# A change to a kernel

A Trainium2 kernel in raw Bass. Each change is traced through the code before it is run; then its result is given, and at the end why.

## The inputs

From the reference program:

~~~python
kernel_name = 'mk_adaln_d1_jaxref_r4_e992a8'
~~~

The reference program's inputs, by name, type and shape:

~~~text
L0_attn_x: float32 [2, 2048, 256]
L0_attn_Wq: float32 [256, 256]
L0_attn_bq: float32 [256]
L0_attn_Wk: float32 [256, 256]
L0_attn_bk: float32 [256]
L0_attn_Wv: float32 [256, 256]
L0_attn_bv: float32 [256]
L0_attn_Wo: float32 [256, 256]
L0_attn_bo: float32 [256]
L0_ffn_norm_gamma: float32 [256]
L0_ffn_slot_norm_gamma: float32 [256]
L0_ffn_slot_embeds: float32 [8, 128, 256]
L0_ffn_w1: float32 [8, 256, 1024]
L0_ffn_b1: float32 [8, 1024]
L0_ffn_w2: float32 [8, 1024, 256]
L0_ffn_b2: float32 [8, 256]
L0_c: float32 [2, 256]
L0_wmod: float32 [256, 1536]
~~~

## The kernel

This version passes the check below. Parts that the changes do not touch are left out, as marked.

~~~python
from contextlib import ExitStack
import concourse.bass as bass
from concourse import mybir
F32 = mybir.dt.float32
BF16 = mybir.dt.bfloat16
FP16 = mybir.dt.float16
I32 = mybir.dt.int32
U32 = mybir.dt.uint32
ALU = mybir.AluOpType
ACT = mybir.ActivationFunctionType
AX = mybir.AxisListType
P = 128
# ... lines 13 to 15 left out
class Count:
    def __init__(self, base=0):
        self.base, self.n = base, 0
    def next(self):
        self.n += 1
        return self.base + self.n
# ... lines 22 to 24 left out
    def take(self, shape, dtype=F32):
        size = 1
        for s in shape:
            size *= s
        words = size if dtype in (F32, I32, U32) else (size + 1) // 2
        ap = self.whole[:, self.at:self.at + words]
        self.at += words
        assert self.at <= self.whole.shape[1], "area is full"
        if dtype != F32:
            ap = ap.bitcast(dtype)
        names = "abcd"[:len(shape)]
        sizes = dict(zip(names[1:], shape[1:]))
        return ap.rearrange(f"p ({' '.join(names)}) -> p {' '.join(names)}", **sizes) if len(shape) > 1 else ap
def row0(ap, i):
    names = "xyz"[:len(ap.shape) - 2]
    inner = " ".join(names)
    return ap[bass.ds(i, 1)].rearrange(f"o p {inner} -> (o p) {inner}")
def row(ap, i):
    names = "xyz"[:len(ap.shape) - 2]
    inner = " ".join(names)
    return ap[:, bass.ds(i, 1)].rearrange(f"p o {inner} -> p (o {names[0]}) {' '.join(names[1:])}")
def adaln_block(nc, x, Wq, bq, Wk, bk, Wv, bv, Wo, bo, gamma, slot_gamma, slot_embeds,
                w1, b1, w2, b2, c, wmod, out):
    B, L, D = x.shape
    E, S, _ = slot_embeds.shape
    HID = w1.shape[2]
# ... lines 51 to 53 left out
    M = E * S
    NT = L // P
    DC = D // P
    HC = HID // P
# ... lines 58 to 76 left out
    with ExitStack() as ctx:
        def sb(name, shape, dt=F32):
            return ctx.enter_context(nc.sbuf_tensor(name, shape, dt))
        def sem(name):
            return ctx.enter_context(nc.semaphore(name))
        PS = ctx.enter_context(nc.psum_tensor("psum", [P, 8, 512], F32))
        X = sb("x_res", [P, B, NT, D])
# ... lines 84 to 88 left out
        gamB = sb("gamma_row", [P, D])
        modC = sb("mod_cols", [P, 2, DC, B])
        modR = sb("mod_rows_sb", [P, B, 4, D])
        SNT = sb("slots_T", [P, DC, M])
        b1s = sb("b1_cols", [P, E, HC])
        identF = sb("identF", [P, P])
# ... lines 95 to 101 left out
        idx_rows = sb("idx_rows", [P, 2], BF16)
        stat6 = sb("stat6", [P, NT, 6])
        mv = sb("mean_var", [P, NT, 2])
        rs_v, rs_y, rs_a = sb("rs_v", [P, NT]), sb("rs_y", [P, NT]), sb("rs_a", [P, NT])
        rstd = sb("rstd", [P, NT])
        rms = sb("rms", [P, NT])
        ss = sb("sumsq", [P, NT])
        spars = sb("sparsity", [P, NT, H])
# ... lines 110 to 116 stand in the diff
        QN = a.take([NT, 3, D], BF16)
        OH = a.take([2, NT, UP], BF16)
        LS = Area(big).take([NT, M])
        sqS = Area(big).take([E, D])
        work = sb("work_area", [P, 12160])
# ... lines 122 to 141 left out
        HB = a.take([DC, NG])
# ... lines 143 to 173 left out
        AT = a.take([2, D])
        XS = a.take([2, D])
# ... lines 176 to 196 stand in the diff
        zero_out = sem("zero_out")
        vstep, pstep, astep = sem("vector_step"), sem("pool_step"), sem("scalar_step")
# ... lines 199 to 202 left out
        vector_held, pool_held = sem("vector_held"), sem("pool_held")
# ... lines 204 to 228 left out
        ao_in = [sem(f"ao_in{i}") for i in range(4)]
        aoT_ready, at_ready, wo_ready, x1_done = sem("aoT_ready"), sem("at_ready"), sem("wo_ready"), sem("x1_done")
# ... lines 231 to 239 stand in the diff
        block = ctx.enter_context(nc.Block())
        x_v = x.rearrange("b (t p) d -> b p t d", p=P)
        out_v = out.rearrange("b (t p) d -> b t p d", p=P)
        rowv = lambda v: v.rearrange("(a d) -> a d", a=1).to_broadcast([P, D])
        heads_rows = [h.rearrange("(t p h) d -> t p (h d)", p=P, h=H) for h in heads_out]
        @block.sync
        def _(sp):
# ... lines 247 to 256 left out
            sp.dma_start(b1s[:], b1.rearrange("e (j p) -> p e j", p=P), allow_slow_non_contiguous=True).then_inc(params_in, 16)
            for b in range(B):
                sp.dma_start(X[:, b], x_v[b]).then_inc(x_in[b], 16)
# ... lines 260 to 271 left out
            for b in range(B):
                sp.dma_start(modR[:, b].rearrange("p k d -> p (k d)"),
                             mod_dram[b:b + 1, 2 * D:6 * D].to_broadcast([P, 4 * D])).then_inc(mod_in, 16)
            for b in range(B):
# ... lines 276 to 298 left out
                with sp.Fori(0, PAIRS) as i:
                    for par in range(2):
# ... lines 301 to 303 left out
                        for n in (3, 2, 1):
                            sp.dma_start(KS[par][at:at + n * DH, 0:K1 + HALF], k_parts[b][0:n, bass.ds(h0, DH), 0:K1 + HALF]).then_inc(kq_in[par], 16)
                            at += n * DH
                        at = 0
                        for r, n in ((0, 3), (1, 2), (2, 1)):
                            for k in range(n):
                                sp.dma_start(QS1[par][at:at + DH, :], q_parts[b][r, bass.ds(h0, DH), :]).then_inc(kq_in[par], 16)
# ... lines 311 to 314 left out
                with sp.Fori(0, PAIRS) as i:
                    for par in range(2):
# ... lines 317 to 319 left out
                        for n in (3, 2, 1):
                            sp.dma_start(K2S[par][at:at + n * DH, :], k_parts[b][0:n, bass.ds(h0, DH), K1:KW]).then_inc(k2_in[par], 16)
# ... lines 322 to 324 left out
                sp.wait_ge(k2_used, (b + 1) * H + 2)
                with sp.Fori(0, NT // 4) as i:
# ... lines 327 to 342 stand in the diff
            sp.wait_ge(zero_out, 64)
        @block.gpsimd
        def _(pool):
            g = nc.gpsimd
# ... lines 347 to 352 stand in the diff
            g.memset(idx_rows[:], 1.0)
            g.memset(below[:], 1.0).then_inc(pstep, 1)
            pool.wait_ge(pstep, ps.next())
            g.affine_select(out=identF[:], in_=identF[:], compare_op=ALU.not_equal, fill=1.0, base=0, pattern=[[-1, P]], channel_multiplier=1)
            g.affine_select(out=identB[:], in_=identB[:], compare_op=ALU.not_equal, fill=1.0, base=0, pattern=[[-1, P]], channel_multiplier=1)
            g.affine_select(out=below[:], in_=below[:], compare_op=ALU.is_gt, fill=0.0, base=0, pattern=[[1, P]], channel_multiplier=-1)
            g.affine_select(out=idx_rows[:], in_=idx_rows[:], compare_op=ALU.is_ge, fill=0.0, base=-(TERMS + 3), pattern=[[0, 2]], channel_multiplier=1)
# ... lines 360 to 364 left out
            g.iota(tmpI[:, UP + 2 * NT:UP + 3 * NT], pattern=[[1, H]], base=0, channel_multiplier=0).then_inc(consts_ready, 1)
            for b in range(B):
                K = 8 + 2 * 3 + 4 * 3
                if b == 0:
                    pool.wait_ge(setup_done, 1)
                base = ps.base + ps.n
                with pool.Fori(0, NG // 2) as i:
                    cn = Count(i * K + base)
                    m = u = 0
                    for par in range(2):
                        for side in range(2):
                            for cc in range(DC):
                                pool.wait_ge(part2_ready, b * 16 + i * 8 + (u + 1))
                                pool.sem_inc(pool_held, 1)
                                g.tensor_tensor(SPL[:, m % 5, 2], R1[:, u % 2], SPL[:, m % 5, 1], ALU.subtract).then_inc(pstep, 1)
                                pool.wait_ge(pstep, cn.next())
# ... lines 381 to 384 left out
                                if side and par:
                                    nd = cc + 1
                                    pool.wait_ge(kd_ready, b * 4 + i * 2 + nd)
                                    pool.sem_inc(pool_held, 1)
                                    g.tensor_tensor(SPL[:, m % 5, 1], KD, SPL[:, m % 5, 0], ALU.subtract).then_inc(pstep, 1)
                                    pool.wait_ge(pstep, cn.next())
# ... lines 391 to 414 left out
                ps = Count(base + 2 * K)
# ... lines 416 to 421 left out
                g.tensor_tensor(nmr, nm, NMv[:, :, 0], ALU.subtract).then_inc(pstep, 1)
                pool.wait_ge(pstep, ps.next())
                g.tensor_copy(NMv[:, :, 1], nmr).then_inc(pstep, 1)
                pool.wait_ge(pstep, ps.next())
                g.tensor_tensor(NMv[:, :, 2], nmr, NMv[:, :, 1], ALU.subtract).then_inc(pstep, 1)
                pool.wait_ge(pstep, ps.next())
# ... lines 428 to 435 left out
                def build(i, par, n):
# ... lines 437 to 439 left out
                    pool.sem_inc(pool_held, 1)
                    g.tensor_copy(SK[:, par, :, 5 * DH:6 * DH], QN[:, :, 2, bass.ds(hd, DH)])
                    g.tensor_copy(SK[:, par, :, TERMS:TERMS + 3], NM[:, :, bass.ds(h, 1)].rearrange("p t o r -> p t (o r)")).then_inc(sk_tail_ready, 1)
                    pool.wait_ge(pv_done, b * H + i * 2 + (n + 1))
                    pool.sem_inc(pool_held, 1)
                    g.tensor_copy(Vh[:, par, :, 0:DH + 1], V[:, :, bass.ds(h, 1)].rearrange("p t o r -> p t (o r)")).then_inc(vh_ready, 1)
                def scatter(i, par, n):
                    pool.wait_ge(on_ready, b * H + i * 2 + (n + 1))
                    pool.sem_inc(pool_held, 1)
                    for j in range(CH):
                        w = min(P, U - j * P)
                        g.indirect_dma_start(
                            out=heads_out[b], out_offset=bass.IndirectOffsetOnAxis(ap=IDX[0:w, par, j:j + 1], axis=0),
# ... lines 453 to 456 left out
                with pool.Fori(0, PAIRS - 1) as i:
                    for par in range(2):
                        scatter(i, par, par)
# ... lines 460 to 488 stand in the diff
            act.wait_ge(params_in, 16 * 16)
            s.activation(ce, cT, ACT.Exp, scale=-1.0).then_inc(sil_ready, 1)
            for e in range(E):
                last = s.activation(sqS[:, e], slotN[:, e], ACT.Square, accum_out=ss[:, e:e + 1])
            last.then_inc(ss_ready, 1)
            act.wait_ge(var_ready, 1)
            s.activation(rs_y[:], rs_v[:], ACT.Sqrt).then_inc(sqrt_done, 1)
            for k in range(4):
                act.wait_ge(snT_ready, k + 1)
                s.activation(SNT[:, k // 2, (k % 2) * 512:(k % 2) * 512 + 512], PS[:, 4 + k], ACT.Identity).then_inc(snT_done, 1)
            for b in range(B):
                act.wait_ge(var_ready, 2 + 3 * b)
# ... lines 501 to 507 stand in the diff
                with act.Fori(0, NG // 2) as i:
                    m = u = 0
                    for par in range(2):
                        for cc in range(DC):
# ... lines 512 to 514 left out
                            s.activation(hT[:, par, cc], PS[:, cc], ACT.Identity, bias=modC[:, 0, cc, b:b + 1],
                                         scale=modC[:, 1, cc, b:b + 1],
                                         accum_out=HB[:, cc, bass.ds(i * 2 + par, 1)]).then_inc(hT_ready, 1)
                        for side in range(2):
                            for cc in range(DC):
                                act.wait_ge(qk_ready, b * 16 + i * 8 + (u + 1))
                                act.wait_ge(parts_out[m % 5], b * 64 + i * 32 + 16 * (m // 5))
                                s.activation(SPL[:, m % 5, 0], PS[:, 2 + u % 2], ACT.Identity,
                                             bias=(bqc, bkc)[side][:, cc:cc + 1]).then_inc(part1_ready, 1)
# ... lines 524 to 527 left out
                with act.Fori(0, PAIRS) as i:
                    n = 0
                    for par in range(2):
                        for t in range(NT + 1):
# ... lines 532 to 536 left out
                            else:
                                s.activation(SMN[:, par], PS[:, 2 * (n % 2), 0:NT], ACT.Identity).then_inc(relu_done, 1)
                            n += 1
                def take_queries(i, par, n):
                    act.wait_ge(gathered, b * H + i * 2 + (n + 3))
                    s.activation(QS[0:TERMS + 5, par, 0:U], PS[0:TERMS + 5, 4, 0:U], ACT.Identity).then_inc(qs_ready, 1)
                def exps(i, par, gs):
                    for k in gs:
# ... lines 545 to 548 left out
                        s.activation(PX[:, slot, :, 0:U], PS[:, 2 * (k % 2):2 * (k % 2) + 2, 0:U], ACT.Exp, scale=SCALE).then_inc(p_ready, 1)
# ... lines 550 to 561 left out
                with act.Fori(0, NT // 2) as i:
                    for par in range(2):
                        act.wait_ge(aoT_ready, b * NT + i * 2 + (par + 5))
                        s.activation(AT[:, par], PS[:, par, 0:D], ACT.Identity).then_inc(at_ready, 1)
                act.wait_ge(var_ready, 3 + 3 * b)
                s.activation(rs_y[:], rs_v[:], ACT.Sqrt).then_inc(sqrt_done, 1)
# ... lines 568 to 600 stand in the diff
            vs = Count()
            def refine(n, out_, mult):
                a_, y_, v_ = rs_a[:, 0:n], rs_y[:, 0:n], rs_v[:, 0:n]
                v.reciprocal(a_, y_).then_inc(vstep, 1)
                dve.wait_ge(vstep, vs.next())
                v.tensor_tensor(a_, a_, v_, ALU.mult).then_inc(vstep, 1)
                dve.wait_ge(vstep, vs.next())
                v.tensor_tensor(a_, a_, y_, ALU.add).then_inc(vstep, 1)
                dve.wait_ge(vstep, vs.next())
                v.reciprocal(a_, a_).then_inc(vstep, 1)
                dve.wait_ge(vstep, vs.next())
                v.tensor_scalar(out_, a_, 2.0 * mult, None, ALU.mult).then_inc(vstep, 1)
                dve.wait_ge(vstep, vs.next())
            dve.wait_ge(sil_ready, 1)
            v.tensor_scalar(ce, ce, 1.0, None, ALU.add).then_inc(vstep, 1)
            dve.wait_ge(vstep, vs.next())
            v.reciprocal(ce, ce).then_inc(vstep, 1)
            dve.wait_ge(vstep, vs.next())
            v.tensor_tensor(silT, cT, ce, ALU.mult).then_inc(sil_ready, 1)
# ... lines 620 to 629 left out
            dve.wait_ge(ss_ready, 1)
            v.memset(rs_v[:], 1.0).then_inc(vstep, 1)
            dve.wait_ge(vstep, vs.next())
            v.tensor_scalar(rs_v[:, 0:E], ss[:, 0:E], NORM_MIN * NORM_MIN, None, ALU.max).then_inc(var_ready, 1)
# ... lines 634 to 656 left out
            for b in range(B):
# ... lines 658 to 740 left out
                n0 = vs.base + vs.n
# ... lines 742 to 765 left out
                n0 = vs.base + vs.n
# ... lines 767 to 848 left out
                n0 = vs.base + vs.n
                with dve.Fori(0, NT // 2) as i:
                    for par in range(2):
                        xt = row(X[:, b], i * 2 + par)
                        v.tensor_tensor(xt, xt, boG[:], ALU.add).then_inc(vstep, 1)
                        dve.wait_ge(vstep, i * 2 + (n0 + par + 1))
                        dve.wait_ge(wo_ready, b * NT + i * 2 + (par + 1))
                        v.tensor_tensor(xt, xt, PS[:, 2 + par, 0:D], ALU.add).then_inc(x1_done, 1)
                        dve.wait_ge(x1_done, b * NT + i * 2 + (par + 1))
                        v.bn_stats(row(stat6[:], i * 2 + par), xt)
                vs = Count(n0 + NT)
                v.memset(rs_a[:], 0.0).then_inc(vstep, 1)
                dve.wait_ge(vstep, vs.next())
                for t in range(NT):
                    last = v.bn_aggr(mv[:, t], stat6[:, t])
                last.then_inc(vstep, 1)
                dve.wait_ge(vstep, vs.next())
# ... lines 866 to 915 stand in the diff
        @block.tensor
        def _(pe):
            mm, tr = nc.tensor.matmul, nc.tensor.transpose
# ... lines 919 to 926 left out
            pe.sem_inc(gathered, 2)
# ... lines 928 to 935 stand in the diff
                    last = mm(PS[0:B, k], silT[:, cc], wmods[:, cc, k * 512:(k + 1) * 512], start=(cc == 0), stop=(cc == DC - 1))
            last.then_inc(mod_ready, 1)
            pe.wait_ge(consts_ready, 1)
            mm(PS[:, 3, 0:P], selh[0:H], selh[0:H], start=True, stop=True).then_inc(mod_ready, 1)
            pe.wait_ge(sn_ready, 1)
            for k in range(4):
                for j in range(4):
                    last = tr(PS[:, 4 + k, j * P:(j + 1) * P], slotN[:, (k % 2) * 4 + j, (k // 2) * P:(k // 2 + 1) * P], identF[:])
                last.then_inc(snT_ready, 1)
# ... lines 945 to 951 stand in the diff
                        pe.wait_ge(xhat_ready, b * 4 + i * 2 + (par + 1))
                        pe.wait_ge(hT_ready, b * 8 + i * 4 + par * 2)
                        for cc in range(DC):
                            for j in range(G):
                                last = tr(PS[:, cc, j * P:(j + 1) * P], XH[:, par, j, cc * P:(cc + 1) * P], identF[:])
# ... lines 957 to 1112 left out
                with pe.Fori(0, NT // 4) as i:
                    for h2 in range(2):
# ... lines 1115 to 1124 left out
                        for par in range(2):
# ... lines 1126 to 1130 left out
                                pe.wait_ge(x1_done, b * NT + i * 4 + (j - 1))
                            for cc in range(DC):
# ... lines 1133 to 1201 stand in the diff
_OUTS = [((2, 2048, 256), 'float32')]
def kernel(**inputs):
# ... lines 1204 to 1219 left out
~~~

## The check

Each version is built for the chip and then run in the instruction-level simulator with its race detector on. The run must end, and the outputs must be finite and agree with the reference within bounds. A version can fail by a data race, a semaphore race, a deadlock, NaN or inf, wrong values, a read of memory that it has not written, or a refusal by the build. The simulator fills memory that was never written with NaN and refuses most reads of bytes that still belong to an earlier tile.

## Change 1, to the kernel above

~~~diff
--- before.py
+++ after.py
@@ -110,7 +110,9 @@
         negmax = sb("negmax", [P, NT, H])
         rank = sb("rank", [P, NT, H])
         NM = sb("negmax_parts", [P, NT, H, 3], BF16)
-        XN = sb("xn", [P, NT, D])
+        XN1 = sb("xn", [P, NT, D + 1])
+        XN = XN1[:, :, 0:D]
+        onesF = sb("onesF", [P, P])
         big = sb("big_area", [P, NT * M])
         a = Area(big)
         V = a.take([NT, H, DH + 1])
@@ -176,21 +178,23 @@
         XT = a.take([2, DC, P])
         sq = a.take([D])
         a = Area(work)
-        LC = a.take([NT, P])
-        E1T = a.take([L])
         E1 = a.take([NT, P])
+        SL = a.take([D])
+        SLT = a.take([DC, P])
+        EB = a.take([D])
         W1 = a.take([DC, HID])
         W2 = a.take([HC, D])
         B2 = a.take([D])
-        SL = a.take([D])
-        SLT = a.take([DC, P])
+        MXR = a.take([M])
         HBs = a.take([HC, P])
+        CM = a.take([M])
         a2 = Area(work)
         E2 = a2.take([2, M])
         E2T = a2.take([2, E, P])
         Y = a2.take([2, D])
         EO = sb("expert_out", [P, E, D])
-        cmx, z1, rz1 = (sb(n, [P, 1]) for n in ("cmx", "z1", "rz1"))
+        cmc = sb("slot_max_col", [P, E])
+        rz1 = sb("rz1", [P, 1])
         nrm, z2, rz2 = (sb(n, [P, NT]) for n in ("nrm", "z2", "rz2"))
         params_in, mod_out, mod_in = sem("params_in"), sem("mod_out"), sem("mod_in")
         x_in = [sem(f"x_in{b}") for b in range(B)]
@@ -231,9 +235,11 @@
         xh2_ready, h2_ready, ss_ready = sem("xh2_ready"), sem("h2_ready"), sem("ss_ready")
         xs_ready, xsT_ready, xt_ready, lg_ready, xn_ready = sem("xs_ready"), sem("xsT_ready"), sem("xt_ready"), sem("lg_ready"), sem("xn_ready")
         rowmax_done, lg_copied = sem("rowmax_done"), sem("lg_copied")
-        w_in = sem("w_in")
-        lc_ready, lcT_ready, cm_ready, e1T_ready, e1x_ready, e1_ready = sem("lc_ready"), sem("lcT_ready"), sem("cm_ready"), sem("e1T_ready"), sem("e1x_ready"), sem("e1_ready")
-        sl_ready, sln_ready, slT_ready, slt_ready = sem("sl_ready"), sem("sln_ready"), sem("slT_ready"), sem("slt_ready")
+        w1_in, w2_in = sem("w1_in"), sem("w2_in")
+        cmax_done, cmT_ready, diag_ready, mxb_ready, mxr_ready = (
+            sem("slot_max_done"), sem("slot_max_turned"), sem("slot_max_diag"), sem("slot_max_spread"), sem("slot_max_rows"))
+        shift0_ready, shift1_ready, e1_ready = sem("shift0_ready"), sem("shift1_ready"), sem("e1_ready")
+        slh_ready, sl_ready, sln_ready, slT_ready, slt_ready = sem("sl_half_ready"), sem("sl_ready"), sem("sln_ready"), sem("slT_ready"), sem("slt_ready")
         h_ready, hb_ready, hg_ready, eo_ready, eo_done = sem("h_ready"), sem("hb_ready"), sem("hg_ready"), sem("eo_ready"), sem("eo_done")
         e2_ready, e2x_ready, e2T_ready, y_ready, y_done = sem("e2_ready"), sem("e2x_ready"), sem("e2T_ready"), sem("y_ready"), sem("y_done")
         y_out = [sem(f"y_out{i}") for i in range(2)]
@@ -327,16 +333,16 @@
                     for j in range(4):
                         sp.wait_ge(aoT_ready, b * NT + i * 4 + (j + 1))
                         sp.dma_start(AO[:, j], row0(heads_rows[b], i * 4 + j)).then_inc(ao_in[j], 16)
-                sp.wait_ge(lg_copied, NT * (b + 1))
-                sp.wait_ge(xt_ready, NT * (b + 1))
                 with sp.Fori(0, E) as e:
-                    sp.wait_ge(eo_done, b * E + e + 1)
-                    sp.dma_start(W1, row0(w1.rearrange("e (c p) n -> e p c n", p=P), e)).then_inc(w_in, 16)
-                    sp.dma_start(W2, row0(w2.rearrange("e (j p) n -> e p j n", p=P), e)).then_inc(w_in, 16)
-                    sp.dma_start(B2, b2[bass.ds(e, 1), :].to_broadcast([P, D])).then_inc(w_in, 16)
+                    sp.wait_ge(h_ready, b * E + e)
+                    sp.dma_start(W1, row0(w1.rearrange("e (c p) n -> e p c n", p=P), e)).then_inc(w1_in, 16)
+                    sp.wait_ge(eo_ready, b * E + e)
+                    sp.dma_start(W2, row0(w2.rearrange("e (j p) n -> e p j n", p=P), e)).then_inc(w2_in, 16)
+                    sp.wait_ge(eo_done, b * E + e)
+                    sp.dma_start(B2, b2[bass.ds(e, 1), :].to_broadcast([P, D])).then_inc(w2_in, 16)
                 with sp.Fori(0, NT // 2) as i:
                     for par in range(2):
-                        sp.wait_ge(y_done, b * NT + i * 2 + (par + 1))
+                        sp.wait_ge(y_done, b * NT + i * 2 + (par + 3))
                         sp.dma_start(row0(out_v[b], i * 2 + par), Y[:, par]).then_inc(y_out[par], 16)
             for par in range(2):
                 sp.wait_ge(y_out[par], B * (NT // 2) * 16)
@@ -347,6 +353,8 @@
             ps = Count()
             g.memset(zeros, 0.0).then_inc(zeros_ready, 1)
             g.memset(onesB[:], 1.0)
+            g.memset(onesF[:], 1.0)
+            g.memset(XN1[:, :, D:D + 1], 1.0)
             g.memset(identF[:], 0.0)
             g.memset(identB[:], 0.0)
             g.memset(selh, 0.0)
@@ -460,29 +468,22 @@
                         build(i, par, par + 2)
                 for par in range(2):
                     scatter(PAIRS - 1, par, par)
-                with pool.Fori(0, NT) as t:
-                    pool.wait_ge(xh2_ready, b * NT + t + 1)
-                    pool.sem_inc(pool_held, 1)
-                    g.tensor_tensor(row(XN[:], t), row(XN[:], t), modR[:, b, 2], ALU.mult).then_inc(pstep, 1)
-                    pool.wait_ge(pstep, t * 2 + (ps.base + ps.n + 1))
-                    pool.sem_inc(pool_held, 1)
-                    g.tensor_tensor(row(XN[:], t), row(XN[:], t), modR[:, b, 1], ALU.add).then_inc(pstep, 1)
-                    pool.wait_ge(pstep, t * 2 + (ps.base + ps.n + 2))
-                    pool.sem_inc(h2_ready, 1)
-                ps = Count(ps.base + ps.n + 2 * NT)
                 with pool.Fori(0, NT // 2) as i:
                     for par in range(2):
                         pool.wait_ge(xs_ready, b * NT + i * 2 + (par + 1))
                         pool.sem_inc(pool_held, 1)
-                        g.tensor_copy(row(XN[:], i * 2 + par), XS[:, par]).then_inc(xn_ready, 1)
-                pool.wait_ge(lg_copied, NT * (b + 1))
+                        g.tensor_copy(row(XN, i * 2 + par), XS[:, par]).then_inc(xn_ready, 1)
+                pool.wait_ge(mxr_ready, b + 1)
                 pool.wait_ge(xn_ready, NT * (b + 1))
-                pool.wait_ge(xt_ready, NT * (b + 1))
-                pool.wait_ge(lg_ready, NT * (b + 1))
-                with pool.Fori(0, E) as e:
-                    pool.wait_ge(lcT_ready, b * E + e + 1)
+                def shift1(e, n):
+                    g.tensor_tensor(E1[:, NT // 2:NT], LS[:, NT // 2:NT, bass.ds((e + n) * S, S)],
+                                    MXR[:, bass.ds((e + n) * S, S)].rearrange("p (o s) -> p o s", o=1).to_broadcast([P, NT // 2, S]),
+                                    ALU.subtract).then_inc(shift1_ready, 1)
+                shift1(0, 0)
+                with pool.Fori(0, E - 1) as e:
+                    pool.wait_ge(sl_ready, b * E + e + 1)
                     pool.sem_inc(pool_held, 1)
-                    g.tensor_copy(LC, LS[:, :, bass.ds(e * S, S)]).then_inc(lc_ready, 1)
+                    shift1(e, 1)
         @block.scalar
         def _(act):
             s = nc.scalar
@@ -501,7 +502,7 @@
                 s.activation(rs_y[:], rs_v[:], ACT.Sqrt).then_inc(sqrt_done, 1)
                 act.wait_ge(mod_in, 16 * 6)
                 if b:
-                    act.wait_ge(y_ready, b * NT)
+                    act.wait_ge(y_ready, b * NT + 2)
                     for par in range(2):
                         act.wait_ge(y_out[par], b * (NT // 2) * 16)
                 act.wait_ge(setup_done, 1)
@@ -568,33 +569,56 @@
                 with act.Fori(0, NT) as t:
                     act.wait_ge(h2_ready, b * NT + t + 1)
                     act.wait_ge(ss_ready, b * NT + t + 1)
-                    s.activation(sq, row(XN[:], t), ACT.Square, accum_out=ss[:, bass.ds(t, 1)]).then_inc(ss_ready, 1)
+                    s.activation(sq, row(XN, t), ACT.Square, accum_out=ss[:, bass.ds(t, 1)]).then_inc(ss_ready, 1)
                 act.wait_ge(var_ready, 4 + 3 * b)
                 s.activation(rs_y[:], rs_v[:], ACT.Sqrt).then_inc(sqrt_done, 1)
-                with act.Fori(0, NT // 2) as i:
-                    for par in range(2):
-                        act.wait_ge(xsT_ready, b * NT + i * 2 + (par + 1))
-                        s.activation(XT[:, par], PS[:, par, 0:D].rearrange("p (c n) -> p c n", c=DC), ACT.Identity).then_inc(xt_ready, 1)
-                    for par in range(2):
-                        act.wait_ge(lg_ready, b * NT + i * 2 + (par + 1))
-                        s.activation(row(LS, i * 2 + par), PS[:, 2 + 2 * par:4 + 2 * par].rearrange("p a n -> p (a n)"), ACT.Identity).then_inc(lg_copied, 1)
-                with act.Fori(0, E) as e:
-                    act.wait_ge(cm_ready, b * E + e + 1)
-                    s.activation(E1T, PS[:, 0:4].rearrange("p a n -> p (a n)"), ACT.Exp, bias=cmx[:], accum_out=z1[:]).then_inc(e1T_ready, 1)
-                    act.wait_ge(e1x_ready, b * E + e + 1)
-                    s.activation(E1[:, 0:8].rearrange("p t n -> p (t n)"), PS[:, 4:6].rearrange("p a n -> p (a n)"), ACT.Identity).then_inc(e1_ready, 1)
-                    act.wait_ge(slT_ready, b * E + e + 1)
-                    s.activation(SLT, PS[:, 1, 0:D].rearrange("p (c n) -> p c n", c=DC), ACT.Identity).then_inc(slt_ready, 1)
+                def turned(i, par, n):
+                    act.wait_ge(xsT_ready, b * NT + i * 2 + (n + 1))
+                    s.activation(XT[:, par], PS[:, par, 0:D].rearrange("p (c n) -> p c n", c=DC), ACT.Identity).then_inc(xt_ready, 1)
+                def keep_logits(i, par):
+                    act.wait_ge(lg_ready, b * NT + i * 2 + (par + 1))
+                    s.activation(row(LS, i * 2 + par), PS[:, 2 + 2 * par:4 + 2 * par].rearrange("p a n -> p (a n)"), ACT.Identity).then_inc(lg_copied, 1)
+                turned(0, 0, 0)
+                with act.Fori(0, NT // 2 - 1) as i:
+                    for par in range(2):
+                        turned(i, 1 - par, par + 1)
+                        keep_logits(i, par)
+                turned(NT // 2 - 1, 1, 1)
+                keep_logits(NT // 2 - 1, 0)
+                keep_logits(NT // 2 - 1, 1)
+                act.wait_ge(mxb_ready, b + 1)
+                s.activation(MXR, PS[:, 6:8].rearrange("p a n -> p (a n)"), ACT.Identity).then_inc(mxr_ready, 1)
+                def dispatch(e, n):
+                    act.wait_ge(shift0_ready, b * E + e + (n + 1))
+                    s.activation(E1[:, 0:NT // 2], E1[:, 0:NT // 2], ACT.Exp).then_inc(e1_ready, 1)
+                    act.wait_ge(shift1_ready, b * E + e + (n + 1))
+                    s.activation(E1[:, NT // 2:NT], E1[:, NT // 2:NT], ACT.Exp).then_inc(e1_ready, 1)
+                def gelu(e):
                     act.wait_ge(hb_ready, b * E + e + 1)
                     s.activation(HBs, HBs, ACT.Gelu).then_inc(hg_ready, 1)
-                act.wait_ge(eo_done, (b + 1) * E + 1)
-                with act.Fori(0, NT // 2) as i:
-                    for par in range(2):
-                        s.activation(E2[:, par], row(LS, i * 2 + par), ACT.Exp, bias=nrm[:, bass.ds(i * 2 + par, 1)],
-                                     accum_out=z2[:, bass.ds(i * 2 + par, 1)]).then_inc(e2_ready, 1)
-                        act.wait_ge(e2x_ready, b * NT + i * 2 + (par + 1))
-                        act.wait_ge(y_ready, b * NT + i * 2)
-                        s.activation(E2T[:, par].rearrange("p e n -> p (e n)"), PS[:, 2 * par:2 * par + 2].rearrange("p a n -> p (a n)"), ACT.Identity).then_inc(e2T_ready, 1)
+                dispatch(0, 0)
+                with act.Fori(0, E - 1) as e:
+                    dispatch(e, 1)
+                    gelu(e)
+                gelu(E - 1)
+                def combine_exp(i, par, n):
+                    t = i * 2 + n
+                    s.activation(E2[:, par], LS[:, t] if isinstance(t, int) else row(LS, t), ACT.Exp, bias=nrm[:, bass.ds(t, 1)],
+                                 accum_out=z2[:, bass.ds(t, 1)]).then_inc(e2_ready, 1)
+                def combine_turned(i, par):
+                    act.wait_ge(e2x_ready, b * NT + i * 2 + (par + 1))
+                    act.wait_ge(y_ready, b * NT + i * 2 + (par + 1))
+                    s.activation(E2T[:, par].rearrange("p e n -> p (e n)"), PS[:, 2 * par:2 * par + 2].rearrange("p a n -> p (a n)"), ACT.Identity).then_inc(e2T_ready, 1)
+                act.wait_ge(eo_ready, (b + 1) * E)
+                act.wait_ge(eo_done, (b + 1) * E)
+                combine_exp(0, 0, 0)
+                combine_exp(0, 1, 1)
+                with act.Fori(0, NT // 2 - 1) as i:
+                    for par in range(2):
+                        combine_turned(i, par)
+                        combine_exp(i, par, par + 2)
+                for par in range(2):
+                    combine_turned(NT // 2 - 1, par)
         @block.vector
         def _(dve):
             v = nc.vector
@@ -866,50 +890,98 @@
                 v.tensor_scalar(rs_v[:], mv[:, :, 1], LN_EPS, None, ALU.add).then_inc(var_ready, 1)
                 dve.wait_ge(sqrt_done, 3 + 3 * b)
                 refine(NT, rstd[:], 1.0)
-                with dve.Fori(0, NT) as t:
-                    v.tensor_scalar(row(XN[:], t), row(X[:, b], t), mv[:, bass.ds(t, 1), 0], rstd[:, bass.ds(t, 1)], ALU.subtract, ALU.mult).then_inc(xh2_ready, 1)
+                with dve.Fori(0, NT // 2) as i:
+                    for par in range(2):
+                        t = i * 2 + par
+                        v.scalar_tensor_tensor(out=row(XN, t), in0=row(X[:, b], t), scalar=mv[:, bass.ds(t, 1), 0], in1=modR[:, b, 2],
+                                               op0=ALU.subtract, op1=ALU.mult).then_inc(xh2_ready, 1)
+                    for par in range(2):
+                        t = i * 2 + par
+                        dve.wait_ge(xh2_ready, b * NT + i * 2 + (par + 1))
+                        v.scalar_tensor_tensor(out=row(XN, t), in0=row(XN, t), scalar=rstd[:, bass.ds(t, 1)], in1=modR[:, b, 1],
+                                               op0=ALU.mult, op1=ALU.add).then_inc(h2_ready, 1)
                 dve.wait_ge(ss_ready, 1 + NT * (b + 1))
                 v.tensor_scalar(rs_v[:], ss[:], NORM_MIN * NORM_MIN, None, ALU.max).then_inc(var_ready, 1)
                 dve.wait_ge(sqrt_done, 4 + 3 * b)
                 refine(NT, rms[:], RMS)
-                with dve.Fori(0, NT // 2) as i:
-                    for par in range(2):
-                        t = i * 2 + par
-                        if par == 0:
-                            dve.wait_ge(xn_ready, b * NT + i * 2)
-                            dve.wait_ge(xsT_ready, b * NT + i * 2)
-                        v.scalar_tensor_tensor(out=XS[:, par], in0=row(XN[:], t), scalar=rms[:, bass.ds(t, 1)], in1=gamB[:], op0=ALU.mult, op1=ALU.mult).then_inc(xs_ready, 1)
-                    for par in range(2):
-                        t = i * 2 + par
-                        dve.wait_ge(lg_copied, b * NT + i * 2 + (par + 1))
-                        v.tensor_reduce(nrm[:, bass.ds(t, 1)], row(LS, t), AX.X, ALU.max, negate=True).then_inc(rowmax_done, 1)
+                def xn_tile(i, par, n):
+                    t = i * 2 + n
+                    v.scalar_tensor_tensor(out=XS[:, par], in0=XN[:, t] if isinstance(t, int) else row(XN, t), scalar=rms[:, bass.ds(t, 1)], in1=gamB[:],
+                                           op0=ALU.mult, op1=ALU.mult).then_inc(xs_ready, 1)
+                def maxima(i, par):
+                    t = i * 2 + par
+                    tile = LS[:, t] if isinstance(t, int) else row(LS, t)
+                    dve.wait_ge(lg_copied, b * NT + i * 2 + (par + 3))
+                    v.tensor_reduce(nrm[:, bass.ds(t, 1)], tile, AX.X, ALU.max, negate=True)
+                    dve.wait_ge(cmax_done, b * (NT + 1) + i * 2 + (par + 1))
+                    v.tensor_tensor(CM, CM, tile, ALU.max).then_inc(cmax_done, 1)
+                v.memset(CM, -3.0e38).then_inc(cmax_done, 1)
+                xn_tile(0, 0, 0)
+                xn_tile(0, 1, 1)
+                with dve.Fori(0, NT // 2 - 1) as i:
+                    for par in range(2):
+                        maxima(i, par)
+                        dve.wait_ge(xn_ready, b * NT + i * 2 + (par + 1))
+                        dve.wait_ge(xsT_ready, b * NT + i * 2 + (par + 1))
+                        xn_tile(i, par, par + 2)
+                for par in range(2):
+                    maxima(NT // 2 - 1, par)
+                dve.wait_ge(cmT_ready, b + 1)
+                v.tensor_reduce(cmc[:], PS[:, 6:8].rearrange("p a (j n) -> p (a j) n", n=P), AX.X, ALU.max).then_inc(vstep, 1)
+                dve.wait_ge(vstep, vs.next())
+                for e in range(E):
+                    last = v.tensor_scalar(CM[:, e * P:(e + 1) * P], identF[:], cmc[:, e:e + 1], None, ALU.mult)
+                last.then_inc(diag_ready, 1)
+                def shift0(e, n):
+                    v.tensor_tensor(E1[:, 0:NT // 2], LS[:, 0:NT // 2, bass.ds((e + n) * S, S)],
+                                    MXR[:, bass.ds((e + n) * S, S)].rearrange("p (o s) -> p o s", o=1).to_broadcast([P, NT // 2, S]),
+                                    ALU.subtract).then_inc(shift0_ready, 1)
+                def slots_out(e, first):
+                    dve.wait_ge(sl_ready, b * E + e + 1)
+                    v.reciprocal(rz1[:], PS[:, 0, D:D + 1]).then_inc(vstep, 1)
+                    dve.wait_ge(vstep, e * 2 + (n0 + (1 if first else 0)))
+                    dve.wait_ge(slT_ready, b * E + e)
+                    v.tensor_scalar(SL, PS[:, 0, 0:D], rz1[:, 0:1], None, ALU.mult).then_inc(sln_ready, 1)
+                    dve.wait_ge(slT_ready, b * E + e + 1)
+                    dve.wait_ge(h_ready, b * E + e)
+                    v.tensor_copy(SLT, PS[:, 1, 0:D].rearrange("p (c n) -> p c n", c=DC)).then_inc(slt_ready, 1)
+                def expert_out(e, m):
+                    dve.wait_ge(eo_ready, b * E + e + (1 - m))
+                    dve.wait_ge(w2_in, b * (E * 32) + e * 32 + 32 * (1 - m))
+                    v.tensor_tensor(EB, PS[:, 4, 0:D], B2, ALU.add).then_inc(vstep, 1)
+                    dve.wait_ge(vstep, e * 2 + (n0 + 2 - m))
+                    v.tensor_tensor(EO[:, bass.ds(e - m, 1)].rearrange("p o d -> p (o d)"), EB, modR[:, b, 3], ALU.mult).then_inc(eo_done, 1)
+                def hidden(e):
+                    dve.wait_ge(h_ready, b * E + e + 1)
+                    dve.wait_ge(eo_ready, b * E + e)
+                    v.tensor_tensor(HBs, PS[:, 2:4].rearrange("p a (j n) -> p (a j) n", n=P),
+                                    b1s[:, bass.ds(e, 1)].rearrange("p o j -> p (o j)").rearrange("p (j o) -> p j o", o=1).to_broadcast([P, HC, P]),
+                                    ALU.add).then_inc(hb_ready, 1)
+                def dve_expert(e, first, last):
+                    if not last:
+                        dve.wait_ge(slh_ready, b * E + e + 1)
+                        shift0(e, 1)
+                    slots_out(e, first)
+                    if not first:
+                        expert_out(e, 1)
+                    hidden(e)
                 n0 = vs.base + vs.n
-                dve.wait_ge(lc_ready, b * E + 1)
-                with dve.Fori(0, E) as e:
-                    dve.wait_ge(lcT_ready, b * E + e + 2)
-                    v.tensor_reduce(cmx[:], PS[:, 0:4].rearrange("p a n -> p (a n)"), AX.X, ALU.max, negate=True).then_inc(cm_ready, 1)
-                    dve.wait_ge(e1x_ready, b * E + e + 1)
-                    v.tensor_copy(E1[:, 8:16].rearrange("p t n -> p (t n)"), PS[:, 6:8].rearrange("p a n -> p (a n)")).then_inc(e1_ready, 1)
-                    v.reciprocal(rz1[:], z1[:]).then_inc(vstep, 1)
-                    dve.wait_ge(vstep, e * 2 + (n0 + 1))
-                    dve.wait_ge(sl_ready, b * E + e + 1)
-                    v.tensor_scalar(SL, PS[:, 0, 0:D], rz1[:, 0:1], None, ALU.mult).then_inc(sln_ready, 1)
-                    dve.wait_ge(h_ready, b * E + e + 1)
-                    v.tensor_tensor(HBs, PS[:, 2:4].rearrange("p a (j n) -> p (a j) n", n=P),
-                                    row(b1s[:], e).rearrange("p (j o) -> p j o", o=1).to_broadcast([P, HC, P]), ALU.add).then_inc(hb_ready, 1)
-                    dve.wait_ge(eo_ready, b * E + e + 1)
-                    v.tensor_tensor(SL, PS[:, 1, 0:D], B2, ALU.add).then_inc(vstep, 1)
-                    dve.wait_ge(vstep, e * 2 + (n0 + 2))
-                    v.tensor_tensor(row(EO[:], e), SL, modR[:, b, 3], ALU.mult).then_inc(eo_done, 1)
+                dve.wait_ge(mxr_ready, b + 1)
+                shift0(0, 0)
+                dve_expert(0, True, False)
+                with dve.Fori(1, E - 1) as e:
+                    dve_expert(e, False, False)
+                dve_expert(E - 1, False, True)
+                expert_out(E - 1, 0)
                 vs = Count(n0 + 2 * E)
                 n0 = vs.base + vs.n
                 with dve.Fori(0, NT // 2) as i:
                     for par in range(2):
                         t = i * 2 + par
-                        dve.wait_ge(e2T_ready, b * NT + i * 2 + (par + 1))
+                        dve.wait_ge(e2_ready, b * NT + i * 2 + (par + 1))
                         v.reciprocal(rz2[:, bass.ds(t, 1)], z2[:, bass.ds(t, 1)]).then_inc(vstep, 1)
                         dve.wait_ge(vstep, i * 2 + (n0 + par + 1))
-                        dve.wait_ge(y_ready, b * NT + i * 2 + (par + 1))
+                        dve.wait_ge(y_ready, b * NT + i * 2 + (par + 3))
                         dve.wait_ge(y_out[par], b * (NT // 2 * 16) + i * 16)
                         v.scalar_tensor_tensor(out=Y[:, par], in0=PS[:, 4 + par, 0:D], scalar=rz2[:, bass.ds(t, 1)], in1=row(X[:, b], t), op0=ALU.mult, op1=ALU.add).then_inc(y_done, 1)
                 vs = Count(n0 + NT)
@@ -928,8 +1000,9 @@
             pe.sem_inc(pv_done, 2)
             pe.sem_inc(p_used, 2)
             pe.sem_inc(aoT_ready, 4)
-            pe.sem_inc(lcT_ready, 1)
-            pe.sem_inc(eo_done, 1)
+            pe.sem_inc(lg_copied, 2)
+            pe.sem_inc(y_ready, 2)
+            pe.sem_inc(y_done, 2)
             pe.wait_ge(sil_ready, 2)
             for k in range(3):
                 for cc in range(DC):
@@ -945,7 +1018,7 @@
             pe.wait_ge(setup_done, 1)
             for b in range(B):
                 if b:
-                    pe.wait_ge(y_done, b * NT)
+                    pe.wait_ge(y_done, b * NT + 2)
                 with pe.Fori(0, NG // 2) as i:
                     u = 0
                     for par in range(2):
@@ -1133,69 +1206,94 @@
                                 last = mm(PS[:, 2 + par, 0:D], AT[:, par, cc * P:(cc + 1) * P], WoG[:, cc], start=(cc == 0), stop=(cc == DC - 1))
                             last.then_inc(wo_ready, 1)
                 pe.wait_ge(x1_done, NT * (b + 1))
-                with pe.Fori(0, NT // 2) as i:
-                    for par in range(2):
-                        pe.wait_ge(xs_ready, b * NT + i * 2 + (par + 1))
-                        if par == 0:
-                            pe.wait_ge(xt_ready, b * NT + i * 2)
+                def turn_tile(i, par, n):
+                    pe.wait_ge(xs_ready, b * NT + i * 2 + (n + 1))
+                    for cc in range(DC):
+                        last = tr(PS[:, par, cc * P:(cc + 1) * P], XS[:, par, cc * P:(cc + 1) * P], identF[:])
+                    last.then_inc(xsT_ready, 1)
+                def logits(i, par):
+                    pe.wait_ge(xt_ready, b * NT + i * 2 + (par + 1))
+                    pe.wait_ge(lg_copied, b * NT + i * 2 + (par + 1))
+                    for k in range(2):
                         for cc in range(DC):
-                            last = tr(PS[:, par, cc * P:(cc + 1) * P], XS[:, par, cc * P:(cc + 1) * P], identF[:])
-                        last.then_inc(xsT_ready, 1)
-                    for par in range(2):
-                        pe.wait_ge(xt_ready, b * NT + i * 2 + (par + 1))
-                        if par == 0:
-                            pe.wait_ge(lg_copied, b * NT + i * 2)
-                        for k in range(2):
-                            for cc in range(DC):
-                                last = mm(PS[:, 2 + 2 * par + k], XT[:, par, cc], SNT[:, cc, k * 512:(k + 1) * 512], start=(cc == 0), stop=(cc == DC - 1))
-                        last.then_inc(lg_ready, 1)
-                pe.wait_ge(rowmax_done, NT * (b + 1))
-                pe.wait_ge(lg_copied, NT * (b + 1))
-                pe.wait_ge(xn_ready, NT * (b + 1))
-                with pe.Fori(0, E) as e:
-                    pe.wait_ge(lc_ready, b * E + e + 1)
+                            last = mm(PS[:, 2 + 2 * par + k], XT[:, par, cc], SNT[:, cc, k * 512:(k + 1) * 512], start=(cc == 0), stop=(cc == DC - 1))
+                    last.then_inc(lg_ready, 1)
+                turn_tile(0, 0, 0)
+                with pe.Fori(0, NT // 2 - 1) as i:
+                    for par in range(2):
+                        pe.wait_ge(xt_ready, b * NT + i * 2 + par)
+                        turn_tile(i, 1 - par, par + 1)
+                        logits(i, par)
+                pe.wait_ge(xt_ready, b * NT + NT - 2)
+                turn_tile(NT // 2 - 1, 1, 1)
+                logits(NT // 2 - 1, 0)
+                logits(NT // 2 - 1, 1)
+                pe.wait_ge(cmax_done, (b + 1) * (NT + 1))
+                for e in range(E):
+                    last = tr(PS[:, 6 + e // 4, (e % 4) * P:(e % 4 + 1) * P], CM[:, e * P:(e + 1) * P], identF[:])
+                last.then_inc(cmT_ready, 1)
+                pe.wait_ge(diag_ready, b + 1)
+                for k in range(2):
+                    last = mm(PS[:, 6 + k], onesF[:], CM[:, k * 512:(k + 1) * 512], start=True, stop=True)
+                last.then_inc(mxb_ready, 1)
+                def slots(e):
                     pe.wait_ge(sln_ready, b * E + e)
+                    for k in range(2):
+                        pe.wait_ge(e1_ready, b * (2 * E) + e * 2 + (k + 1))
+                        for t in range(k * (NT // 2), (k + 1) * (NT // 2)):
+                            last = mm(PS[:, 0, 0:D + 1], E1[:, t], XN1[:, t], start=(t == 0), stop=(t == NT - 1))
+                        last.then_inc((slh_ready, sl_ready)[k], 1)
+                def outputs(e, m):
+                    pe.wait_ge(w2_in, b * (E * 32) + e * 32 + 32 * (1 - m))
+                    pe.wait_ge(hg_ready, b * E + e + (1 - m))
+                    pe.wait_ge(eo_done, b * E + e - m)
+                    for j in range(HC):
+                        last = mm(PS[:, 4, 0:D], HBs[:, j], W2[:, j], start=(j == 0), stop=(j == HC - 1))
+                    last.then_inc(eo_ready, 1)
+                def hidden(e):
+                    pe.wait_ge(sln_ready, b * E + e + 1)
                     pe.wait_ge(slt_ready, b * E + e)
-                    pe.wait_ge(hb_ready, b * E + e)
-                    pe.wait_ge(eo_done, b * E + e + 1)
-                    for t in range(NT):
-                        last = tr(PS[:, t // 4, (t % 4) * P:(t % 4 + 1) * P], LC[:, t], identF[:])
-                    last.then_inc(lcT_ready, 1)
-                    pe.wait_ge(e1T_ready, b * E + e + 1)
-                    for t in range(NT):
-                        last = tr(PS[:, 4 + t // 4, (t % 4) * P:(t % 4 + 1) * P], E1T[:, t * P:(t + 1) * P], identF[:])
-                    last.then_inc(e1x_ready, 1)
-                    pe.wait_ge(e1_ready, b * (2 * E) + e * 2 + 2)
-                    for t in range(NT):
-                        last = mm(PS[:, 0, 0:D], E1[:, t], XN[:, t], start=(t == 0), stop=(t == NT - 1))
-                    last.then_inc(sl_ready, 1)
-                    pe.wait_ge(sln_ready, b * E + e + 1)
                     for cc in range(DC):
                         last = tr(PS[:, 1, cc * P:(cc + 1) * P], SL[:, cc * P:(cc + 1) * P], identF[:])
                     last.then_inc(slT_ready, 1)
-                    pe.wait_ge(w_in, b * (E * 48) + e * 48 + 48)
+                    pe.wait_ge(w1_in, b * (E * 16) + e * 16 + 16)
+                    pe.wait_ge(hb_ready, b * E + e)
                     pe.wait_ge(slt_ready, b * E + e + 1)
                     for j in range(HC):
                         for cc in range(DC):
                             last = mm(PS[:, 2 + j // 4, (j % 4) * P:(j % 4 + 1) * P], W1[:, cc, j * P:(j + 1) * P], SLT[:, cc], start=(cc == 0), stop=(cc == DC - 1))
                     last.then_inc(h_ready, 1)
-                    pe.wait_ge(hg_ready, b * E + e + 1)
-                    for j in range(HC):
-                        last = mm(PS[:, 1, 0:D], HBs[:, j], W2[:, j], start=(j == 0), stop=(j == HC - 1))
-                    last.then_inc(eo_ready, 1)
-                pe.wait_ge(eo_done, (b + 1) * E + 1)
-                with pe.Fori(0, NT // 2) as i:
-                    for par in range(2):
-                        pe.wait_ge(e2_ready, b * NT + i * 2 + (par + 1))
-                        for e in range(E):
-                            last = tr(PS[:, 2 * par + e // 4, (e % 4) * P:(e % 4 + 1) * P], E2[:, par, e * P:(e + 1) * P], identF[:])
-                        last.then_inc(e2x_ready, 1)
-                        pe.wait_ge(e2T_ready, b * NT + i * 2 + (par + 1))
-                        if par == 0:
-                            pe.wait_ge(y_done, b * NT + i * 2)
-                        for e in range(E):
-                            last = mm(PS[:, 4 + par, 0:D], E2T[:, par, e], EO[:, e], start=(e == 0), stop=(e == E - 1))
-                        last.then_inc(y_ready, 1)
+                pe.wait_ge(xn_ready, NT * (b + 1))
+                pe.wait_ge(lg_copied, NT * (b + 1) + 2)
+                slots(0)
+                hidden(0)
+                with pe.Fori(1, E) as e:
+                    slots(e)
+                    outputs(e, 1)
+                    hidden(e)
+                outputs(E - 1, 0)
+                def turn_weights(i, par, n):
+                    pe.wait_ge(e2_ready, b * NT + i * 2 + (n + 1))
+                    for e in range(E):
+                        last = tr(PS[:, 2 * par + e // 4, (e % 4) * P:(e % 4 + 1) * P], E2[:, par, e * P:(e + 1) * P], identF[:])
+                    last.then_inc(e2x_ready, 1)
+                def mix(i, par):
+                    pe.wait_ge(e2T_ready, b * NT + i * 2 + (par + 1))
+                    pe.wait_ge(y_done, b * NT + i * 2 + (par + 1))
+                    for e in range(E):
+                        last = mm(PS[:, 4 + par, 0:D], E2T[:, par, e], EO[:, e], start=(e == 0), stop=(e == E - 1))
+                    last.then_inc(y_ready, 1)
+                pe.wait_ge(eo_done, (b + 1) * E)
+                turn_weights(0, 0, 0)
+                with pe.Fori(0, NT // 2 - 1) as i:
+                    for par in range(2):
+                        pe.wait_ge(e2T_ready, b * NT + i * 2 + par)
+                        turn_weights(i, 1 - par, par + 1)
+                        mix(i, par)
+                pe.wait_ge(e2T_ready, b * NT + NT - 2)
+                turn_weights(NT // 2 - 1, 1, 1)
+                mix(NT // 2 - 1, 0)
+                mix(NT // 2 - 1, 1)
 _INS = ['L0_attn_x', 'L0_attn_Wq', 'L0_attn_bq', 'L0_attn_Wk', 'L0_attn_bk', 'L0_attn_Wv', 'L0_attn_bv',
         'L0_attn_Wo', 'L0_attn_bo', 'L0_ffn_norm_gamma', 'L0_ffn_slot_norm_gamma', 'L0_ffn_slot_embeds',
         'L0_ffn_w1', 'L0_ffn_b1', 'L0_ffn_w2', 'L0_ffn_b2', 'L0_c', 'L0_wmod']
~~~

### Trace

1. The diff, hunk by hunk.
- XN becomes the first D columns of XN1 [P, NT, D+1]; onesF is added.
- The work area is re-laid, with EB, MXR and CM new, and LC and E1T go; outside it cmc is new, and cmx and z1 go.
- Semaphores: w_in splits into w1_in and w2_in; slot-maximum, shift and slh semaphores appear.
- SP: the lg_copied and xt_ready waits are gone, weight waits are per buffer, and y_done is offset by 2.
- Pool: memsets added, the modulation moves to Vector, `shift1` replaces the LC copy.
- Scalar, Vector and Tensor: logits, experts and combine are pipelined. lg_copied, y_ready and y_done are preset to 2; the lcT_ready and eo_done presets go.

2. Work layout. E1 0–2048, SL to 2304, SLT to 2560, EB to 2816, W1 (2·1024) to 4864, W2 to 6912, B2 to 7168, MXR to 8192, HBs to 9216, CM to 10240. This fits 12160. The overlay is E2 0–2048, E2T to 4096, Y to 4608. Growth elsewhere is about 64 + 512 + 32 bytes; the full SBUF total cannot be formed.

3. First weight load. For b=0, e=0, `sp.wait_ge(h_ready, b * E + e)` waits for 0, so W1, W2 and B2 start behind the AO loads. Do AT, XS, XT or sq overlap them? Their area's start is left out. If it begins with AO (4·256 words), AO, AT, XS, XT and sq take 1024+512+512+512+256 = 2816 words, exactly where W1 now starts. That agrees with an intended split, but the printed lines do not prove it. By then SP has passed aoT_ready up to 16, twelve tiles turned with the preset of 4, so attention reads are past.

4. Ones column. `g.memset(XN1[:, :, D:D + 1], 1.0)` precedes the counted `below` memset and `consts_ready`, and PE waits for consts_ready. Later writes touch only columns 0 to D-1. Bank 0 receives 257 fp32 columns, under 512. Does `row(XN, t)` merge a size-1 dim of stride 257 with 256 elements? `row0` of the rearranged w1 already merges a size-1 dim with a mismatched stride (262144 against 128·1024), so the form has a precedent.

5. Modulation. (x−mean)·modR2, then ·rstd + modR1, equals the old formula. The second op waits for xh2_ready b·NT+2i+par+1; Scalar waits for h2_ready, now incremented on Vector. The two pstep counts per tile left with their `ps` adjustment.

6. Logits, tile n = 2i+par. PE waits for xt_ready n before turning tile n+1 into bank 1−par, so tile n−1 has been copied. `logits` waits for lg_copied n+1; less the preset 2, n−1 copies are done, so tile n−2 has left those banks. Scalar overwrites XT[1−par] with tile n+1 only after keep_logits(n−1), which waited for lg_ready n. The tail: loop i=6 ends with turn 14 and logits 13; then turn 15, logits 14 and 15. Each engine handles sixteen.

7. Vector in that loop: maxima(0,0) needs logits 0, which sit behind turn 1, needing xs_ready 2, already issued. maxima(0,1) needs turn 2, and xn_tile(0,0,2) precedes it. XS[par] is rewritten after xn_ready and xsT_ready n+1. No cycle here.

8. Slot maxima. The CM memset gives cmax_done 1; tile t waits for b·17+t+1; PE waits for (b+1)·17. Transposes put [slot, lane] in banks 6 and 7; the reduction gives cmc [P, 8]; identF times cmc is a diagonal per expert, and ones.T times it spreads the maxima to every partition. CM is overwritten after cmT_ready, and banks 6 and 7 after diag_ready. The zero entries are products with finite values. Any error in the shift cancels, since the ones column sums the same exponentials.

9. E1 reuse. shift0 of expert e+1 writes tiles 0–7 after slh_ready e+1, set by the eighth matmul; shift1 writes tiles 8–15 after sl_ready e+1. `e1_ready` counts two per expert. Pool's operands are all SBUF. shift1(0) waits for mxr_ready and all xn_ready, so XS is free.

10. Expert counts. vstep: e=0 gives n0+1; e=1 gives n0+2 and, in expert_out(1,1), 2+n0+1 = n0+3; e=7 gives n0+14 and n0+15; expert_out(7,0) waits for 14+n0+2 = n0+16. Total 2E matches `Count(n0 + 2 * E)`.

11. Expert cycle, could it deadlock? PE at e: slots(e), outputs(e−1), hidden(e). outputs(e−1) needs eo_done e−1, done by Vector in trip e−1, and gelu(e−1), which Scalar runs after exponentials of e, whose shifts came after slots(e−1). It also needs B2[e−1], issued after eo_done e−1. W1[e] is issued next after h_ready e. Vector in slots_out(e) waits for slT_ready e+1, behind outputs(e−1), not behind its own later expert_out. The chain advances.

12. Expert buffers. HBs is rewritten after eo_ready e; banks 2–3 after hb_ready; bank 4 after eo_done; SLT after h_ready e; SL after slT_ready e; bank 0 after sln_ready. The warning on shared DMA semaphores matters for w2_in: the Trainium skill's DMA page says two transfers in flight can fill each other's count. Here both W2 and B2 are required at each 32, and W2[e+1] waits for eo_ready, which follows that full count. w1_in has one load in flight.

13. Combine, tile n. E2[par] is refilled after e2x_ready n+1; E2T[par] after y_ready n+1 (mix n−2 done); bank 4+par after y_done n+1. Vector waits for y_ready n+3, SP for y_done n+3. E2, E2T and Y overlay E1 through W1, all read before eo_done (b+1)·E. The next batch's waits became b·NT+2 on Scalar and PE. Any unseen wait on a shifted semaphore stands in lines left out.

14. Weighing. No printed count or bank disagrees. The riskiest new access is the early W1 load; it rests on area starts that are not shown, with the 2816-word match in its favour. The expert loop's reused banks are closed by sln_ready, slt_ready, hb_ready and eo_done, and the E1 halves by slh_ready and sl_ready. The expected result is a pass; if it fails, a data race on the early weight load is the likeliest.

Verdict before the run: it passes the check (chance of passing: 77 in 100).

### Result

The version passed the check.

## Why change 1 passed

A near version deadlocked:

~~~text
DeadlockException: Deadlock detected!
simulate(): machine quiescent with 6 timeline(s) still parked — deadlock:
  Core 0: DVE waits for an instruction of its own.
  The program has branches, so an instruction said to be still to come may never run.
  Core 0: DVE is stuck at I-4783 (EventSemaphore, just before kernel.py:944): vector_step (Sem106) is 206 and must be >= 207. DVE I-4777 (Reciprocal, kernel.py:941) adds 1 on each pass of its loop, and DVE is stuck in that loop at I-4783; 61 more instructions would add to it.
[cut]
~~~

From that version to this one:

~~~diff
--- before.py
+++ after.py
@@ -937,8 +937,8 @@
                                     MXR[:, bass.ds((e + n) * S, S)].rearrange("p (o s) -> p o s", o=1).to_broadcast([P, NT // 2, S]),
                                     ALU.subtract).then_inc(shift0_ready, 1)
-                def slots_out(e):
+                def slots_out(e, first):
                     dve.wait_ge(sl_ready, b * E + e + 1)
                     v.reciprocal(rz1[:], PS[:, 0, D:D + 1]).then_inc(vstep, 1)
-                    dve.wait_ge(vstep, e * 2 + (n0 + 1))
+                    dve.wait_ge(vstep, e * 2 + (n0 + (1 if first else 0)))
                     dve.wait_ge(slT_ready, b * E + e)
                     v.tensor_scalar(SL, PS[:, 0, 0:D], rz1[:, 0:1], None, ALU.mult).then_inc(sln_ready, 1)
@@ -950,5 +950,5 @@
                     dve.wait_ge(w2_in, b * (E * 32) + e * 32 + 32 * (1 - m))
                     v.tensor_tensor(EB, PS[:, 4, 0:D], B2, ALU.add).then_inc(vstep, 1)
-                    dve.wait_ge(vstep, e * 2 + (n0 + 2 * (1 - m)))
+                    dve.wait_ge(vstep, e * 2 + (n0 + 2 - m))
                     v.tensor_tensor(EO[:, bass.ds(e - m, 1)].rearrange("p o d -> p (o d)"), EB, modR[:, b, 3], ALU.mult).then_inc(eo_done, 1)
                 def hidden(e):
@@ -962,5 +962,5 @@
                         dve.wait_ge(slh_ready, b * E + e + 1)
                         shift0(e, 1)
-                    slots_out(e)
+                    slots_out(e, first)
                     if not first:
                         expert_out(e, 1)
~~~

The tightest place is the count on `vector_step` inside the expert loop. Trip 0 adds one, the reciprocal. Every later trip adds two: the reciprocal of e, then the EB add for expert e−1. A last EB add follows the loop. So the reciprocal of trip e is increment 2e for e ≥ 1 but 1 for e = 0, and the EB add in trip e is increment 2e+1.

The printed lines match: `e * 2 + (n0 + (1 if first else 0))` gives n0+1, n0+2, … n0+14. `e * 2 + (n0 + 2 - m)` gives n0+3 … n0+15, then n0+16 with m = 0, which is `Count(n0 + 2 * E)`.

The near version kept `e * 2 + (n0 + 1)` on every trip. At e = 1 that asks for n0+3 while only n0+2 increments exist; the third stands after the wait on the same engine. The message shows this: 206 held, 207 needed, just after the Reciprocal, so n0 is 204.

Its other line, `n0 + 2 * (1 - m)`, asked only n0+2 at e = 1, already met before the EB add finished. That would not order EB's read after its write (not run).

The deciding rule comes from code and message: a wait cannot exceed the increments that can precede it.

On a chip. No chip run of this version is shown, and a pass in the simulator leaves that open.

The trace in hindsight. The forecast was right. Step 10 decided it: n0+1, n0+2, n0+3, then n0+14, n0+15 and n0+16 all recount. Step 3 rests on left-out lines for the area holding AO, AT, XS, XT and sq, as it says; step 2 cannot form the SBUF total, and step 13 leaves waits on shifted semaphores to unseen lines. The pass settles for the checker that the space suffices, that `row(XN, t)` builds over the 257-column tile, and that the early W1 load met no reported race; the area starts themselves stay unprinted.

To carry over. When a loop is software-pipelined so that its first trip skips an increment and an epilogue adds it, recount each wait on that semaphore for the first, second and last trip and the epilogue, checking both that the value can be reached and that it is not already met early.
